# Deepening the expert-routing pipeline by one block (second `permb` buffer, reordered routing stages on four engines) and staging expert inputs through a four-slot ring

A Trainium2 kernel in raw Bass, reviewed for correctness before it was run.

## The reference

~~~python
import numpy as np
import jax
import jax.numpy as jnp
def _softmax(x, axis=-1):
    return jax.nn.softmax(x, axis=axis)
def _gelu(x):
    return jax.nn.gelu(x, approximate=True)
def _silu(x):
    return jax.nn.silu(x)
def _sigmoid(x):
    return jax.nn.sigmoid(x)
def _layernorm(x, axis=-1, eps=1e-05):
    m = jnp.mean(x, axis=axis, keepdims=True)
    v = jnp.var(x, axis=axis, keepdims=True)
    return (x - m) / jnp.sqrt(v + eps)
def _scatter_add(tgt, idx, src, axis=0):
    return tgt.at[idx].add(src)
def _segment_sum(src, seg, n):
    return jax.ops.segment_sum(src, seg, n)
kernel_name = 'mk_flamingo_gated_d1_seqx_r4_7d5304'
def setup_inputs(seed: int=0):
    np.random.seed(seed)
    _w = jnp.asarray
    def _rec_inputs():
        import jax
        import jax.numpy as jnp
        _rk = jax.random.key(seed)
        x = -0.0002928 + 1 * jax.random.normal(jax.random.fold_in(_rk, 1), (16, 128, 256), jnp.float32)
        _lenS = 128 - jax.random.randint(jax.random.fold_in(_rk, 7), (16,), 0, max(1, 128 // 4) + 1, jnp.int32)
        _lenS2 = 128 - jax.random.randint(jax.random.fold_in(_rk, 8), (16,), 0, max(1, 128 // 4) + 1, jnp.int32)
        _ctx_1024P = jax.random.normal(jax.random.fold_in(_rk, 11), (16, 16, 256), jnp.float32)
        _ctx_1024c = jax.random.dirichlet(jax.random.fold_in(_rk, 511), 0.3 * jnp.ones((16,), jnp.float32), (16, 128))
        _ctx_1024t = jnp.einsum('bsk,bkd->bsd', _ctx_1024c, _ctx_1024P)
        _ctx_1024t = _ctx_1024t * jax.lax.rsqrt(jnp.mean(jnp.square(_ctx_1024t)) + 1e-12) * 0.953939
        ctx_1024 = -1.39393e-06 + 0.999914 * (_ctx_1024t + 0.3 * jax.random.normal(jax.random.fold_in(_rk, 611), (16, 128, 256), jnp.float32))
        _g = jax.random.normal(jax.random.fold_in(_rk, 9001), (2, 1), jnp.float32)
        _g = jnp.sign(_g) * jnp.maximum(jnp.abs(_g), 1.0) + (_g == 0) * 1.0
        g_xattn = _g[0]
        g_ffn = _g[1]
        return (x, ctx_1024, g_xattn, g_ffn)
    x, ctx_1024, g_xattn, g_ffn = _rec_inputs()
    def _L0_xattn_setup():
        import jax, jax.numpy as jnp
        import numpy as np
        NUM_HEADS = 16
        key = jax.random.key(seed)
        ks = jax.random.split(key, 8)
        B, S, E = (2, 512, 256)
        std = 0.02
        return {'q': jax.random.normal(ks[0], (B, S, E), dtype=jnp.float32), 'k': jax.random.normal(ks[1], (B, S, E), dtype=jnp.float32), 'v': jax.random.normal(ks[2], (B, S, E), dtype=jnp.float32), 'Wq': jax.random.normal(ks[3], (E, E), dtype=jnp.float32) * std, 'Wk': jax.random.normal(ks[4], (E, E), dtype=jnp.float32) * std, 'Wv': jax.random.normal(ks[5], (E, E), dtype=jnp.float32) * std, 'Wo': jax.random.normal(ks[6], (E, E), dtype=jnp.float32) * std, 'bo': jnp.zeros((E,), dtype=jnp.float32)}
    _L0_xattn_all = _L0_xattn_setup()
    _L0_xattn_in = {k: v for k, v in _L0_xattn_all.items() if k in ('Wq', 'Wk', 'Wv', 'Wo', 'bo')}
    del _L0_xattn_all
    def _L0_ffn_setup():
        import jax, jax.numpy as jnp
        import numpy as np
        DM = 256
        NEXPERTS = 32
        EXPERTSETS = 4
        EXPERTSIZE = 32
        BATCH, SEQ = (4, 512)
        key = jax.random.key(seed)
        k0, k1, k2, k3 = jax.random.split(key, 4)
        scale = 0.02
        x = jax.random.normal(k0, (BATCH, SEQ, DM), jnp.float32)
        controller = jax.random.normal(k1, (DM, NEXPERTS, EXPERTSETS), jnp.float32) * scale
        f1 = jax.random.normal(k2, (DM, NEXPERTS, EXPERTSETS, EXPERTSIZE), jnp.float32) * scale
        bias = jnp.zeros((NEXPERTS, EXPERTSETS, EXPERTSIZE), jnp.float32)
        f2 = jax.random.normal(k3, (NEXPERTS, EXPERTSETS, EXPERTSIZE, DM), jnp.float32) * scale
        return {'x': x, 'controller': controller, 'f1': f1, 'bias': bias, 'f2': f2}
    _L0_ffn_all = _L0_ffn_setup()
    _L0_ffn_in = {k: v for k, v in _L0_ffn_all.items() if k in ('controller', 'f1', 'bias', 'f2')}
    del _L0_ffn_all
    return {'x': x, 'ctx_1024': ctx_1024, 'g_xattn': g_xattn, 'g_ffn': g_ffn, 'L0_xattn_Wq': _L0_xattn_in['Wq'], 'L0_xattn_Wk': _L0_xattn_in['Wk'], 'L0_xattn_Wv': _L0_xattn_in['Wv'], 'L0_xattn_Wo': _L0_xattn_in['Wo'], 'L0_xattn_bo': _L0_xattn_in['bo'], 'L0_ffn_controller': _L0_ffn_in['controller'], 'L0_ffn_f1': _L0_ffn_in['f1'], 'L0_ffn_bias': _L0_ffn_in['bias'], 'L0_ffn_f2': _L0_ffn_in['f2']}
def reference(x, ctx_1024, g_xattn, g_ffn, L0_xattn_Wq, L0_xattn_Wk, L0_xattn_Wv, L0_xattn_Wo, L0_xattn_bo, L0_ffn_controller, L0_ffn_f1, L0_ffn_bias, L0_ffn_f2):
    import jax
    import jax.numpy as jnp
    def _L0_xattn_ref(q, k, v, Wq, Wk, Wv, Wo, bo):
        import jax, jax.numpy as jnp
        import numpy as np
        NUM_HEADS = 16
        B, S, E = q.shape
        H = NUM_HEADS
        D = E // H
        Q = (q @ Wq.T).reshape(B, S, H, D).transpose(0, 2, 1, 3)
        K = (k @ Wk.T).reshape(B, S, H, D).transpose(0, 2, 1, 3)
        V = (v @ Wv.T).reshape(B, S, H, D).transpose(0, 2, 1, 3)
        scores = jnp.einsum('bhsd,bhtd->bhst', Q, K)
        causal = jnp.tril(jnp.ones((S, S), dtype=bool))
        scores = jnp.where(causal, scores, -jnp.inf)
        scores = scores / np.sqrt(D).astype(np.float32)
        attn = jax.nn.softmax(scores, axis=-1)
        out = jnp.einsum('bhst,bhtd->bhsd', attn, V)
        out = out.transpose(0, 2, 1, 3).reshape(B, S, E)
        return out @ Wo.T + bo
    def _L0_ffn_ref(x, controller, f1, bias, f2):
        import jax, jax.numpy as jnp
        import numpy as np
        DM = 256
        NEXPERTS = 32
        EXPERTSETS = 4
        EXPERTSIZE = 32
        BATCH, SEQ = (4, 512)
        B, L, d = x.shape
        t = controller.shape[1]
        g = L // t
        grouped = x.reshape(B, g, t, d)
        logits = jnp.einsum('bgtd,des->bgtes', grouped, controller)
        tie = jnp.linspace(0.0, 1e-06, t, dtype=logits.dtype).reshape(t, 1, 1)
        logits = logits + tie
        perm = (logits == jnp.max(logits, axis=-3, keepdims=True)).astype(x.dtype)
        perm = jax.lax.stop_gradient(perm)
        dispatched = jnp.einsum('bgtd,bgtes->bgesd', grouped, perm)
        inner = jax.nn.relu(jnp.einsum('bgesd,desf->bgesf', dispatched, f1) + bias)
        intermediate = jnp.einsum('bgesf,esfd->bgesd', inner, f2)
        out = jnp.einsum('bgesd,bgtes->bgtd', intermediate, perm)
        return out.reshape(B, L, d)
    x = x + jnp.tanh(g_xattn[0]) * _L0_xattn_ref(_layernorm(x, axis=-1), ctx_1024, ctx_1024, L0_xattn_Wq, L0_xattn_Wk, L0_xattn_Wv, L0_xattn_Wo, L0_xattn_bo)
    x = x + jnp.tanh(g_ffn[0]) * _L0_ffn_ref(_layernorm(x, axis=-1), L0_ffn_controller, L0_ffn_f1, L0_ffn_bias, L0_ffn_f2)
    return x
_drawn_inputs = setup_inputs
def setup_inputs(seed=0):
    import zlib
    import numpy as np
    out = dict(_drawn_inputs(seed))
    spreads = {'L0_xattn_bo': (0.0, 0.1), 'L0_ffn_bias': (0.0, 0.553)}
    factors = {'L0_xattn_Wq': 8.0, 'L0_xattn_Wk': 8.0}
    for name, (base, spread) in spreads.items():
        noise = np.random.default_rng([zlib.crc32(name.encode()), seed]).standard_normal(out[name].shape)
        drawn = base * np.exp(spread * noise) if base else spread * noise
        out[name] = jnp.asarray(drawn.astype(out[name].dtype))
    for name, factor in factors.items():
        out[name] = (out[name] * factor).astype(out[name].dtype)
    return out
~~~

## The kernel before

This version passed the check below.

Parts that the change does not touch are left out, as marked.

~~~python
from contextlib import ExitStack
import concourse.bass as bass
from concourse import mybir
F32 = mybir.dt.float32
F32R = mybir.dt.float32r
I32 = mybir.dt.int32
BF16 = mybir.dt.bfloat16
ALU = mybir.AluOpType
ACT = mybir.ActivationFunctionType
AX_X = mybir.AxisListType.X
P = 128
NB = 16
E = 256
KH = E // P
H = 16
D = E // H
HC = 4
NC = H // HC
DP = 32
VP = 3 * D
NE, NS, F = 32, 4, 32
SLOTS = NE * NS
T = 32
NG = P // T
GROUPS = NB * NG
RING = 4
XC = 4
RSTD_STAGES = 13
EPS = 1e-5
RSQRT_SEED = float(0x5F3759DF)
NEG = -(2.0 ** 100)
def build(nc, x, ctxT, wattn, gbo, ctrl, wexp, constf, out):
    with ExitStack() as ctx:
        def sb(name, shape, dt=F32):
            return ctx.enter_context(nc.sbuf_tensor(name, shape, dt))
        def sem(name):
            return ctx.enter_context(nc.semaphore(name))
        bank = [ctx.enter_context(nc.psum_tensor(f"bank{i}", [P, 512], F32)) for i in range(8)]
        cf = sb("cf", [P, P + HC + P + NG + DP])
        ident = cf[:, 0:P]
        headmask = cf[:, P:P + HC]
        tie = cf[:, P + HC:P + HC + P]
        groupmask = cf[:, P + HC + P:P + HC + P + NG]
        mask = cf[:, P + HC + P + NG:P + HC + P + NG + DP]
        cb = sb("cb", [P, P + HC * DP], BF16)
        identb = cb[:, 0:P]
# ... lines 47 to 63 left out
        xT = sb("xT", [P, KH, P])
        cTh = sb("cTh", [P, 2, KH, P], F32R)
        cTl = sb("cTl", [P, 2, KH, P], F32R)
        cT = sb("cT", [P, 2, KH, P])
        kd = sb("kd", [P, 2, KH, HC, P])
        qz = sb("qz", [P, 2, KH, 2, P])
        va = sb("va", [P, 2, H, VP])
        nmax = sb("nmax", [P, H])
        pr = sb("pr", [P, 2, HC, P])
        pT = sb("pT", [P, 2, HC * P])
        psum = sb("psum", [P, H])
        rsum = sb("rsum", [P, H])
        onTh = sb("onTh", [P, KH, P], F32R)
        onTl = sb("onTl", [P, KH, P], F32R)
        rT = sb("rT", [P, KH, P])
        rh = sb("rh", [P, 4, E], F32R)
        rl = sb("rl", [P, 4, E], F32R)
        lt = sb("lt", [P, P])
        gmax = sb("gmax", [P, NG])
        pc = sb("pc", [P, 2, P])
        permT = sb("permT", [P, NB, P])
        permb = sb("permb", [P, NG, P], F32R)
        routed = sb("routed", [P, KH, GROUPS, SLOTS])
        wx = sb("wx", [P, RING, KH * P + E + 1])
        xe = sb("xe", [P, 2, KH, NS, GROUPS])
        hb = sb("hb", [P, 2, NS, GROUPS])
        yg = sb("yg", [P, 2, KH, NG, SLOTS])
        pg = sb("pg", [P, 2, P])
        ys = sb("ys", [P, 2, NG, E])
        x_loaded = [sem(f"x_loaded{i}") for i in range(NB // XC)]
        consts_loaded = sem("consts_loaded")
        maskb_ready = sem("maskb_ready")
        small_loaded = sem("small_loaded")
        gates_loaded = sem("gates_loaded")
        w_loaded = [sem(f"w_loaded{i}") for i in range(4)]
        ctx_loaded = [sem(f"ctx_loaded{i}") for i in range(2)]
        wx_loaded = [sem(f"wx_loaded{i}") for i in range(RING)]
        stored = sem("stored")
        zeroed = sem("zeroed")
        above_ready = sem("above_ready")
        w_high = sem("w_high")
        w_ready = sem("w_ready")
        dve_step = sem("dve_step")
        act_warm = sem("act_warm")
        stats_ready = sem("stats_ready")
        tanh_ready = sem("tanh_ready")
# ... lines 110 to 134 left out
        av_done = sem("av_done")
        rn_ready = sem("rn_ready")
        rh_ready = sem("rh_ready")
        rl_ready = sem("rl_ready")
        rT_done = sem("rT_done")
        rT_ready = sem("rT_ready")
        lg_done = sem("lg_done")
        lt_ready = sem("lt_ready")
        gmax_ready = sem("gmax_ready")
        perm_ready = sem("perm_ready")
# ... lines 145 to 160 left out
        BS, BT, BO, BK, BQ, BY = bank[0:2], bank[2], bank[3:5], bank[5], bank[6], bank[7]
        XQ = BQ[:, E:2 * E]
        block = ctx.enter_context(nc.Block())
        @block.sync
        def _(sp):
# ... lines 166 to 171 left out
            sp.dma_start(ctrl_sb[:, :, :], ctrl).then_inc(small_loaded, 16)
            for r in range(RING):
                sp.dma_start(wx[:, r], wexp[r]).then_inc(wx_loaded[r], 16)
            with sp.Fori(1, NB // 2) as i:
                b = i * 2
                for k in range(2):
                    sp.wait_ge(c_ready, b + (k - 1))
                    sp.wait_ge(k_done, b + (k - 1))
                    sp.dma_start(cT[:, k], ctxT[b + k]).then_inc(ctx_loaded[k], 16)
            with sp.Fori(1, NE // RING) as i:
                e = i * RING
                for r in range(RING):
                    sp.wait_ge(e_done, e + (r - RING + 1))
                    sp.dma_start(wx[:, r], wexp[e + r]).then_inc(wx_loaded[r], 16)
            with sp.Fori(0, NB // 2) as i:
                b = i * 2
# ... lines 188 to 192 left out
        def _(pool):
# ... lines 194 to 203 left out
            def bias_x(b):
                pool.wait_ge(xn_ready, b + 1)
                pool.tensor_tensor(xs[:, b, :], xs[:, b, :], bo_sb[:, :], ALU.add).then_inc(xb_ready, 1)
            def attend(b, k, first=False, final=False):
                for c in range(NC):
                    pool.wait_ge(p_ready, b * NC + (c + 1))
                    pool.wait_ge(rsum_ready, b * NC + (c + 1))
                    pool.tensor_tensor(pr[:, c % 2], pr[:, c % 2],
                                       rsum[:, c * HC:(c + 1) * HC, None].to_broadcast([P, HC, P]), ALU.mult)\
                        .then_inc(pn_ready, 1)
                    if c == 0 and not first and not final:
                        split_context(1 - k, b + 2)
                    if c == 1 and not final:
                        bias_x(b + 1)
            for k in range(2):
                split_context(k, k + 1)
            pool.wait_ge(bo_ready, 1)
            bias_x(0)
            attend(0, 0, first=True)
            with pool.Fori(0, NB // 2 - 1) as i:
                b = i * 2 + 1
                attend(b, 1)
                attend(b + 1, 0)
            attend(NB - 1, 1, final=True)
            def split_rows(b, k4):
                pool.wait_ge(rh_ready, b + 1)
                pool.tensor_tensor(rl[:, k4], xn[:, k4], rh[:, k4].bitcast(F32), ALU.subtract).then_inc(rl_ready, 1)
            def keep_perm(b, k):
                pool.wait_ge(perm_ready, b + 1)
                pool.tensor_copy(permT[:, b, :], pc[:, k, :]).then_inc(permT_kept, 1)
            for b in range(2):
                split_rows(b, b)
            with pool.Fori(0, NB // 4 - 1) as i:
                b = i * 4
                for k4 in range(4):
                    split_rows(b + (k4 + 2), (k4 + 2) % 4)
                    keep_perm(b + k4, k4 % 2)
            for k4 in range(4):
                if k4 < 2:
                    split_rows(NB - 2 + k4, k4 + 2)
                keep_perm(NB - 4 + k4, k4 % 2)
            pool.wait_ge(permT_kept, NB)
            for k in range(2):
                pool.tensor_copy(pg[:, k, :], permT[:, k, :]).then_inc(pg_ready, 1)
            with pool.Fori(1, NB // 2) as i:
                b = i * 2
                for k in range(2):
                    pool.wait_ge(c_done, b + (k - 1))
                    pool.tensor_copy(pg[:, k, :], permT[:, b + k, :]).then_inc(pg_ready, 1)
        @block.tensor
        def _(pe):
            def transpose_x(b, k):
                for h in range(KH):
                    last = pe.transpose(XQ[:, h * P:(h + 1) * P], xn[:, k, h * P:(h + 1) * P], ident)
                last.then_inc(xT_done, 1)
            def project(dst, weight, src, done):
                for o in range(KH):
                    for i in range(KH):
                        last = pe.matmul(dst[:, o * P:(o + 1) * P], weight[:, i, o * P:(o + 1) * P],
                                         src[:, i, :], start=(i == 0), stop=(i == KH - 1))
                last.then_inc(done, 1)
# ... lines 265 to 270 left out
            def scores(k, c):
                bs = BS[c % 2][:, :].rearrange("p (h t) -> p h t", h=HC)
                for j in range(P // DP):
                    r = slice(j * DP, (j + 1) * DP)
                    pe.matmul(bs[r, :, r], identb[:, r], causal, start=True, stop=False,
                              tile_position=(0, j * DP), skip_group_check=True)
                for j in range(P // DP):
                    r = slice(j * DP, (j + 1) * DP)
                    last = pe.matmul(bs[r, :, 0:(j + 1) * DP], qz[:, k, c // 2, c % 2, r],
                                     kd[:, k, c // 2, :, 0:(j + 1) * DP], start=False, stop=True,
                                     tile_position=(0, j * DP), skip_group_check=True)
                last.then_inc(s_done, 1)
            def transpose_p(c):
# ... lines 284 to 286 left out
            def weigh_v(k, c):
                odd = c % 2
                o = (c // 2) * P
                for j in range(HC):
                    last = pe.matmul(BO[k][j * DP:(j + 1) * DP, o:o + P], va[:, k, c * HC + j, D * (1 - odd):][:, 0:DP],
                                     pT[:, c % 2, j * P:(j + 1) * P], start=(odd == 0), stop=(odd == 1),
                                     tile_position=(0, j * DP), skip_group_check=True)
                last.then_inc(av_done, 1)
            def attend(b, k, first=False, second=False, third=False, final=False):
                for c in range(NC):
                    n = b * NC + c
                    if c == 0:
                        pe.wait_ge(q_ready, b + 1)
                        pe.wait_ge(k_ready, b + 1)
                    if not first or c >= 2:
                        pe.wait_ge(p_ready, n - 1)
                    scores(k, c)
                    if not first or c == 3:
                        if c == 0 or c == 3:
                            pe.wait_ge(pT_ready_dve, 2 * b + (0 if c == 0 else 1))
                        else:
                            pe.wait_ge(pT_ready_act, 2 * b + (c - 2))
                        if c == 3:
                            pe.wait_ge(v_ready, b + 1)
                            if not first and not second:
                                pe.wait_ge(onTl_ready, b - 1)
                        weigh_v(k if c == 3 else 1 - k, (c - 3) % NC)
                    if not first or c >= 2:
                        pe.wait_ge(pn_ready, n - 1)
                        transpose_p((c - 2) % NC)
                    if c == 0 and not final:
                        pe.wait_ge(c_high, b + 2)
                        pe.wait_ge(v_ready, b + 1)
                        project(BK, wk, cT[:, 1 - k], k_done)
                    if c == 1 and not first and not second:
                        pe.wait_ge(onTl_ready, b - 1)
                        if not third:
# ... lines 324 to 350 left out
            pe.wait_ge(above_ready, 2)
            attend(0, 0, first=True)
            pe.wait_ge(w_ready, 2)
            attend(1, 1, second=True)
            attend(2, 0, third=True)
            with pe.Fori(1, (NB - 1) // 2) as i:
                b = i * 2 + 1
                attend(b, 1)
                attend(b + 1, 0)
            attend(NB - 1, 1, final=True)
            pe.wait_ge(pT_ready_dve, 2 * NB)
            weigh_v(1, 1)
# ... lines 363 to 365 left out
            pe.wait_ge(x1_ready, NB - 2)
            project_rows(BY, onTh, onTl, WO, y_done)
            pe.wait_ge(pT_ready_act, 2 * NB - 1)
            weigh_v(1, 2)
            pe.wait_ge(pn_ready, NB * NC)
            transpose_p(3)
            pe.wait_ge(pT_ready_act, 2 * NB)
            weigh_v(1, 3)
            pe.wait_ge(onTl_ready, NB)
            pe.wait_ge(x1_ready, NB - 1)
            project_rows(BY, onTh, onTl, WO, y_done)
            BR, BL, BP = bank[0], bank[1], bank[2]
            BD = ((bank[3], bank[4]), (bank[5], bank[6]))
            def transpose_r(k4):
                for h in range(KH):
                    last = pe.transpose(BR[:, h * P:(h + 1) * P], xn[:, k4, h * P:(h + 1) * P], ident)
                last.then_inc(rT_done, 1)
            def logits():
                for h in range(KH):
                    last = pe.matmul(BL[:, 0:P], ctrl_sb[:, h, :], rT[:, h, :], start=(h == 0), stop=(h == KH - 1))
                last.then_inc(lg_done, 1)
            def route(b, k4, first=False, early=False, left=NB):
                k = k4 % 2
                pe.wait_ge(perm_ready, b + 1)
                if not first:
                    pe.wait_ge(pm_ready, b)
                pe.transpose(BP[:, 0:P], pc[:, k, :], ident).then_inc(pm_done, 1)
                if left > 1:
                    pe.wait_ge(rT_ready, b + 2)
                    pe.wait_ge(lt_ready, b + 1)
                    logits()
                if left > 2:
                    pe.wait_ge(rn_ready, b + 3)
                    transpose_r((k4 + 2) % 4)
                pe.wait_ge(pm_ready, b + 1)
                pe.wait_ge(rl_ready, b + 1)
                if not early:
                    pe.wait_ge(d_kept, b - 1)
                for h in range(KH):
                    for q, part in enumerate((rh, rl)):
                        last = pe.matmul(BD[k][h][:, :], part[:, k4, h * P:(h + 1) * P],
                                         permb[:, :, :].rearrange("p g s -> p (g s)"), start=(q == 0), stop=(q == 1))
                last.then_inc(d_done, 1)
            pe.wait_ge(small_loaded, 16)
            pe.wait_ge(rn_ready, 1)
            transpose_r(0)
            pe.wait_ge(rT_ready, 1)
            logits()
            pe.wait_ge(rn_ready, 2)
            transpose_r(1)
            for b in range(4):
                route(b, b, first=(b == 0), early=(b < 2))
            with pe.Fori(1, (NB - 4) // 4) as i:
                b = i * 4
                for k4 in range(4):
                    route(b + k4, k4)
            for k4 in range(4):
                route(NB - 4 + k4, k4, left=4 - k4)
            BH, BE = bank[0:2], bank[2:4]
            def expert_in(k4):
                k = k4 % 2
                for s in range(NS):
                    for h in range(KH):
                        last = pe.matmul(BH[k][s * F:(s + 1) * F, 0:GROUPS],
                                         wx[:, k4, h * P + s * F:h * P + (s + 1) * F], xe[:, k, h, s, :],
                                         start=(h == 0), stop=(h == KH - 1), tile_position=(0, s * F))
                last.then_inc(h_done, 1)
            def expert_out(k4):
                k = k4 % 2
                for h in range(KH):
                    last = pe.matmul(BE[k][:, h * E:(h + 1) * E], wx[:, k4, KH * P + h * P:KH * P + (h + 1) * P],
                                     hb[:, k].rearrange("p s g -> p (s g)"), start=True, stop=True)
                last.then_inc(e_done, 1)
            def expert(e, k4, loads, first=False, final=False):
                if not final:
                    pe.wait_ge(wx_loaded[(k4 + 1) % 4], loads)
                    pe.wait_ge(xe_ready, e + 2)
                    if not first:
                        pe.wait_ge(h_ready, e)
                    expert_in((k4 + 1) % 4)
                pe.wait_ge(h_ready, e + 1)
                if not isinstance(e, int) or e >= 2:
                    pe.wait_ge(e_kept, e - 1)
                expert_out(k4)
            pe.wait_ge(d_kept, NB)
            pe.wait_ge(wx_loaded[0], 16)
            pe.wait_ge(xe_ready, 1)
            expert_in(0)
            for e in range(4):
                expert(e, e, 16 if e < 3 else 32, first=(e == 0))
            with pe.Fori(1, (NE - 4) // 4) as i:
                e = i * 4
                for k4 in range(4):
                    expert(e + k4, k4, e * 4 + (16 if k4 < 3 else 32))
            for k4 in range(4):
                expert(NE - 4 + k4, k4, 16 * (NE // 4), final=(k4 == 3))
            BY2, BC = (bank[4:6], bank[6:8]), bank[0:2]
            def transpose_y(k):
                for g in range(NG):
                    for h in range(KH):
                        o = (g % 2) * E + h * P
                        last = pe.transpose(BY2[k][g // 2][:, o:o + P], yg[:, k, h, g, :], ident)
                last.then_inc(yT_done, 1)
            def combine(b, k, early=False, final=False):
                if not final:
                    pe.wait_ge(yg_ready, b + 2)
# ... lines 472 to 475 left out
                pe.wait_ge(pg_ready, b + 1)
                if not early:
                    pe.wait_ge(yo_ready, b - 1)
                for g in range(NG):
                    last = pe.matmul(BC[k][g * T:(g + 1) * T, 0:E], pg[:, k, g * T:(g + 1) * T],
                                     ys[:, k, g, :], start=True, stop=True, tile_position=(0, g * T))
                last.then_inc(c_done, 1)
            pe.wait_ge(e_kept, NE)
            pe.wait_ge(yg_ready, 1)
            transpose_y(0)
            combine(0, 0, early=True)
            combine(1, 1, early=True)
            with pe.Fori(1, (NB - 2) // 2) as i:
                b = i * 2
                for k in range(2):
                    combine(b + k, k)
            combine(NB - 2, 0)
            combine(NB - 1, 1, final=True)
        @block.scalar
        def _(act):
# ... lines 496 to 517 left out
            def context_high(k):
                act.activation(cTh[:, k], cT[:, k], ACT.Copy).then_inc(c_high, 1)
            def softmax(b, k, loads=None, first=False, second=False, final=False):
                for c in range(NC):
                    n = b * NC + c
                    if not first or c >= 2:
                        act.wait_ge(pT_done, n - 1)
                    if c < 2 and not first:
                        keep_pT(c)
                    act.wait_ge(max_ready, n + 1)
# ... lines 528 to 531 left out
                    last.then_inc(p_ready, 1)
                    if c == 0 and loads is not None:
                        act.wait_ge(ctx_loaded[k], loads)
                        context_high(k)
# ... lines 536 to 538 left out
                    if c == 3:
                        if not final:
                            act.wait_ge(v_done, b + 2)
                            keep_v(1 - k)
                        if not first:
                            act.wait_ge(av_done, b * NC)
                            if not second:
# ... lines 546 to 556 left out
            keep_v(0)
            softmax(0, 0, 32, first=True)
            softmax(1, 1, 32, second=True)
            softmax(2, 0, 48)
            with act.Fori(1, NB // 2 - 2) as i:
# ... lines 562 to 565 left out
            softmax(NB - 2, 0)
            softmax(NB - 1, 1, final=True)
            act.wait_ge(pT_done, NB * NC - 1)
            keep_pT(0)
            act.wait_ge(pT_done, NB * NC)
            keep_pT(1)
            act.wait_ge(av_done, NB * NC)
            act.wait_ge(y_done, NB - 1)
            keep_onT(1)
            def keep_r():
                act.activation(rT[:, :, :], bank[0][:, 0:E].rearrange("p (h t) -> p h t", h=KH), ACT.Copy)\
                    .then_inc(rT_ready, 1)
            def keep_d(b, k):
                act.wait_ge(d_done, b + 1)
                for h in range(KH):
                    last = act.activation(routed[:, h, bass.ds(b * NG, NG), :],
                                          bank[3 + 2 * k + h][:, :].rearrange("p (g s) -> p g s", g=NG), ACT.Copy)
                last.then_inc(d_kept, 1)
            def rows_high(b, k4):
                act.wait_ge(rn_ready, b + 1)
                act.activation(rh[:, k4], xn[:, k4], ACT.Copy).then_inc(rh_ready, 1)
            def route(b, k4, left=NB):
                if left > 2:
                    rows_high(b + 2, (k4 + 2) % 4)
                    act.wait_ge(rT_done, b + 3)
                    keep_r()
                keep_d(b, k4 % 2)
            for b in range(2):
                rows_high(b, b)
                act.wait_ge(rT_done, b + 1)
                keep_r()
            with act.Fori(0, NB // 4 - 1) as i:
                b = i * 4
                for k4 in range(4):
                    route(b + k4, k4)
            for k4 in range(4):
                route(NB - 4 + k4, k4, left=4 - k4)
            with act.Fori(0, NE // 2) as i:
                e = i * 2
                for k in range(2):
                    act.wait_ge(e_done, e + (k + 1))
                    act.activation(routed[:, :, :, bass.ds((e + k) * NS, NS)],
                                   bank[2 + k][:, :].rearrange("p (h s g) -> p h g s", h=KH, s=NS), ACT.Copy)\
                        .then_inc(e_kept, 1)
            with act.Fori(0, NB // 2) as i:
                b = i * 2
                for k in range(2):
                    act.wait_ge(yT_done, b + (k + 1))
                    for q in range(2):
                        last = act.activation(ys[:, k, 2 * q:2 * q + 2, :],
                                              bank[4 + 2 * k + q][:, :].rearrange("p (g e) -> p g e", g=2), ACT.Copy)
                    last.then_inc(ys_ready, 1)
        @block.vector
        def _(dve):
            steps = [0]
            def step(ins):
                steps[0] += 1
                ins.then_inc(dve_step, 1)
            def rstd(stage, lo, hi):
                m, q, v, y, t = mv[:, lo:hi, 0], mv[:, lo:hi, 1], ve[:, lo:hi], rs[:, lo:hi], nt[:, lo:hi]
                if stage > 0:
                    dve.wait_ge(dve_step, steps[0])
                if stage == 0:
                    dve.tensor_tensor(m, stats[:, lo:hi, 1], stats[:, lo:hi, 4], ALU.add)
                    dve.tensor_tensor(q, stats[:, lo:hi, 1], stats[:, lo:hi, 4], ALU.subtract)
                    step(dve.tensor_tensor(v, stats[:, lo:hi, 2], stats[:, lo:hi, 5], ALU.add))
                elif stage == 1:
                    dve.tensor_scalar(m, m, 0.5, None, ALU.mult)
                    dve.tensor_scalar(v, v, 1.0 / E, EPS, ALU.mult, ALU.add)
                    step(dve.tensor_tensor(q, q, q, ALU.mult))
                elif stage == 2:
                    step(dve.scalar_tensor_tensor(v, q, 0.25, v, ALU.mult, ALU.add))
                elif stage == 3:
                    dve.tensor_scalar(y.bitcast(I32), v.bitcast(I32), -0.5, RSQRT_SEED, ALU.mult, ALU.add)
                    step(dve.tensor_scalar(q, v, -0.5, None, ALU.mult))
                elif stage % 3 == 1:
                    step(dve.tensor_tensor(t, q, y, ALU.mult))
                elif stage % 3 == 2:
                    step(dve.tensor_tensor(t, t, y, ALU.mult))
                else:
# ... lines 646 to 658 left out
            rstd_ready()
            for stage in range(RSTD_STAGES):
                rstd(stage, 0, XC)
            rstd_ready()
            def split_weight(m):
# ... lines 664 to 666 left out
                dve.tensor_tensor(wl[:, m], w[:, 2 + m], wh[:, m].bitcast(F32), ALU.subtract).then_inc(w_ready, 1)
            def normalize(b, k, ready):
                dve.tensor_scalar(xn[:, k, :], xs[:, b, :], mv[:, b, 0:1], rs[:, bass.ds(b, 1)],
                                  ALU.subtract, ALU.mult).then_inc(ready, 1)
            def keep_k(k, h):
                return dve.tensor_tensor(kd[:, k, h], BK[:, None, h * P:(h + 1) * P].to_broadcast([P, HC, P]),
                                         headmask[:, :, None].to_broadcast([P, HC, P]), ALU.mult)
            def keep_x(b):
                dve.wait_ge(xT_done, b + 1)
# ... lines 676 to 686 left out
            def keep_pT(c):
                dve.tensor_copy(pT[:, c % 2, :], BT[:, :]).then_inc(pT_ready_dve, 1)
            def attend(b, k, first=False, second=False, last_but_one=False, final=False, rows=None):
                late = not first and not second
                for c in range(NC):
                    n = b * NC + c
                    dve.wait_ge(s_done, n + 1)
                    dve.tensor_reduce(nmax[:, c * HC:(c + 1) * HC], BS[c % 2][:, :].rearrange("p (j t) -> p j t", j=HC),
                                      AX_X, ALU.max, negate=True).then_inc(max_ready, 1)
                    if rows is not None:
                        rstd(3 * c, *rows)
                    if not first or c >= 1:
                        inverse_sums(n - 1, (c - 1) % NC)
                    if rows is not None:
                        rstd(3 * c + 1, *rows)
                    if c == 0 and late:
# ... lines 703 to 709 left out
                    if c == 1 and not final:
                        keep_k(1 - k, 1).then_inc(k_ready, 1)
                        keep_x(b + 1)
                    if rows is not None:
                        rstd(3 * c + 2, *rows)
                    if first:
                        statistics(XC + c, XC + c + 1)
                    if second:
                        statistics(2 * XC + 2 * c, 2 * XC + 2 * (c + 1))
                    if c == 2 and late:
# ... lines 720 to 723 left out
                        dve.bn_stats(stats[:, b - 2, :], xs[:, b - 2, :]).then_inc(stats_ready, 1)
                    if c == 3 and rows is not None:
                        rstd(RSTD_STAGES - 1, *rows)
                    if c == 3 and not final and not last_but_one:
                        normalize(b + 2, 0, xn_ready)
            normalize(0, 0, xn_ready)
            dve.wait_ge(consts_loaded, 16)
            dve.wait_ge(k_done, 1)
# ... lines 732 to 734 left out
            split_weight(0)
            normalize(1, 0, xn_ready)
            dve.wait_ge(gates_loaded, 16)
            dve.wait_ge(tanh_ready, 1)
            dve.tensor_scalar(bo_sb[:, :], bo_sb[:, :], tg[:, 0:1], None, ALU.mult).then_inc(bo_ready, 1)
            split_weight(1)
            attend(0, 0, first=True)
            rstd_ready()
            attend(1, 1, second=True, rows=(XC, 2 * XC))
            rstd_ready()
            attend(2, 0)
            attend(3, 1, rows=(2 * XC, NB))
            rstd_ready()
            with dve.Fori(2, (NB - 2) // 2) as i:
                b = i * 2
                for k in range(2):
                    attend(b + k, k)
            attend(NB - 2, 0, last_but_one=True)
            dve.wait_ge(stats_ready, NB - 3)
            attend(NB - 1, 1, final=True, rows=(0, NB - 3))
            inverse_sums(NB * NC - 1, NC - 1)
            low_part(NB - 2, 0)
# ... lines 757 to 760 left out
                dve.wait_ge(x1_ready, b + 1)
                dve.bn_stats(stats[:, b, :], xs[:, b, :]).then_inc(stats_ready, 1)
            finish_attention(NB - 2)
            rstd_ready()
            normalize(0, 0, rn_ready)
            low_part(NB - 1, 1)
            for b in range(1, 3):
                normalize(b, b, rn_ready)
            finish_attention(NB - 1)
            lg = lt[:, :].rearrange("p (g t) -> p g t", g=NG)
            def add_ramp(b):
                dve.wait_ge(lg_done, b + 1)
                dve.tensor_tensor(lt[:, :], bank[1][:, 0:P], tie, ALU.add).then_inc(lt_ready, 1)
            def pick(b, k, early):
                dve.wait_ge(lt_ready, b + 1)
                dve.tensor_reduce(gmax[:, :], lg, AX_X, ALU.max).then_inc(gmax_ready, 1)
                dve.wait_ge(gmax_ready, b + 1)
                if not early:
                    dve.wait_ge(permT_kept, b - 1)
                dve.tensor_tensor(pc[:, k, :].rearrange("p (g t) -> p g t", g=NG), lg,
                                  gmax[:, :, None].to_broadcast([P, NG, T]), ALU.is_equal).then_inc(perm_ready, 1)
            def spread(b):
                dve.wait_ge(pm_done, b + 1)
                dve.tensor_tensor(permb[:, :, :], bank[2][:, None, 0:P].to_broadcast([P, NG, P]),
                                  groupmask[:, :, None].to_broadcast([P, NG, P]), ALU.mult).then_inc(pm_ready, 1)
            def route(b, k4, early=False, left=NB, stages=()):
                spread(b)
                for stage in stages[:2]:
                    rstd(stage, NB - 3, NB)
                if left > 1:
                    add_ramp(b + 1)
                if left > 3:
                    normalize(b + 3, (k4 + 3) % 4, rn_ready)
                for stage in stages[2:]:
                    rstd(stage, NB - 3, NB)
                if left > 1:
                    pick(b + 1, (k4 + 1) % 2, early)
            add_ramp(0)
            pick(0, 0, True)
            dve.wait_ge(stats_ready, NB)
            for b in range(4):
                route(b, b, early=(b == 0), stages=range(4 * b, min(4 * b + 4, RSTD_STAGES)))
            rstd_ready()
            with dve.Fori(1, (NB - 4) // 4) as i:
                b = i * 4
                for k4 in range(4):
                    route(b + k4, k4)
            for k4 in range(4):
                route(NB - 4 + k4, k4, left=4 - k4)
            def stage(e, k):
                dve.tensor_copy(xe[:, k].rearrange("p h s g -> p h g s"),
                                routed[:, :, :, bass.ds(e * NS, NS)]).then_inc(xe_ready, 1)
            def hidden(e, k4, loads=None, early=False, left=NE):
                k = k4 % 2
                if not early:
                    dve.wait_ge(e_done, e - 1)
                dve.wait_ge(wx_loaded[k4], loads)
                dve.wait_ge(h_done, e + 1)
                for s in range(NS):
                    r = slice(s * F, (s + 1) * F)
                    last = dve.tensor_scalar(hb[r, k, s, :], bank[k][r, 0:GROUPS], wx[r, k4, KH * P + E:],
                                             0.0, ALU.add, ALU.max)
                last.then_inc(h_ready, 1)
                if left > 2:
                    stage(e + 2, k)
            dve.wait_ge(d_kept, NB)
            stage(0, 0)
            stage(1, 1)
            dve.wait_ge(zeroed, 3)
            for e in range(4):
                hidden(e, e, 16, early=(e < 2))
            with dve.Fori(1, NE // 4 - 1) as i:
                e = i * 4
                for k4 in range(4):
                    hidden(e + k4, k4, i * 16 + 16)
            for k4 in range(4):
                hidden(NE - 4 + k4, k4, 16 * (NE // 4), left=4 - k4)
            def stage_y(b, k):
                dve.tensor_copy(yg[:, k], routed[:, :, bass.ds(b * NG, NG), :]).then_inc(yg_ready, 1)
            def finish(b, k):
                dve.wait_ge(c_done, b + 1)
                dve.scalar_tensor_tensor(xs[:, b, :], bank[k][:, 0:E], tg[:, 1:2], xs[:, b, :], ALU.mult, ALU.add)\
                    .then_inc(yo_ready, 1)
            dve.wait_ge(e_kept, NE)
            stage_y(0, 0)
            stage_y(1, 1)
            for k in range(2):
                dve.wait_ge(yT_done, k + 1)
                stage_y(k + 2, k)
# ... lines 850 to 858 left out
def constants():
    import numpy as np
    rows = np.arange(P)
    ident = np.eye(P, dtype=np.float32)
    heads = ((rows[:, None] // D) % HC == np.arange(HC)[None, :]).astype(np.float32)
    step = np.arange(T, dtype=np.float32) * (np.float32(1e-6) / np.float32(T - 1))
    ramp = np.broadcast_to(np.tile(step, NG)[None, :], (P, P))
    groups = (rows[:, None] // T == np.arange(NG)[None, :]).astype(np.float32)
    mask = np.where(np.arange(DP)[None, :] <= rows[:, None] % DP, 0.0, NEG).astype(np.float32)
    return np.concatenate([ident, heads, ramp, groups, mask], axis=1)
def kernel(**inputs):
# ... lines 870 to 876 left out
    wo = a["L0_xattn_Wo"].T.reshape(KH, NC // KH, HC, D, E).transpose(0, 2, 1, 3, 4).reshape(E, E)
    f1 = a["L0_ffn_f1"].reshape(KH, P, NE, NS * F).transpose(2, 1, 0, 3).reshape(NE, P, KH * NS * F)
    f2 = a["L0_ffn_f2"].reshape(NE, NS * F, E)
    laid = {
        "x": a["x"],
# ... lines 882 to 884 left out
        "ctrl": halves(a["L0_ffn_controller"].reshape(E, SLOTS)),
        "wexp": _np.concatenate([f1, f2, a["L0_ffn_bias"].reshape(NE, NS * F, 1)], axis=2),
        "constf": constants(),
    }
    nc = _bacc.Bacc("TRN2", target_bir_lowering=False, num_devices=1)
    arrays, args = {}, []
    for name, v in laid.items():
        v = _np.ascontiguousarray(v)
        arrays[f"in_{name}_dram"] = v
        args.append(nc.dram_tensor(f"in_{name}_dram", v.shape, _mybir.dt.from_np(v.dtype), kind="ExternalInput").ap())
    args.append(nc.dram_tensor("out_0_dram", (NB, P, E), F32, kind="ExternalOutput").ap())
# ... lines 896 to 899 left out
~~~

## The change

The change runs the routing phase one block further ahead. The transpose and expansion of block b+1's permutation are issued before block b's dispatch matmuls, so the tensor engine need not wait for the vector engine between them. `permb` gets two slots, and normalisation, row splitting, logits and picks each move one block earlier. The expert phase gets a four-slot `xe`, so inputs are staged three experts ahead.

~~~diff
--- before.py
+++ after.py
@@ -81,12 +81,12 @@
         lt = sb("lt", [P, P])
         gmax = sb("gmax", [P, NG])
         pc = sb("pc", [P, 2, P])
         permT = sb("permT", [P, NB, P])
-        permb = sb("permb", [P, NG, P], F32R)
+        permb = sb("permb", [P, 2, NG, P], F32R)
         routed = sb("routed", [P, KH, GROUPS, SLOTS])
         wx = sb("wx", [P, RING, KH * P + E + 1])
-        xe = sb("xe", [P, 2, KH, NS, GROUPS])
+        xe = sb("xe", [P, RING, KH, NS, GROUPS])
         hb = sb("hb", [P, 2, NS, GROUPS])
         yg = sb("yg", [P, 2, KH, NG, SLOTS])
         pg = sb("pg", [P, 2, P])
         ys = sb("ys", [P, 2, NG, E])
@@ -230,18 +230,18 @@
                 pool.tensor_tensor(rl[:, k4], xn[:, k4], rh[:, k4].bitcast(F32), ALU.subtract).then_inc(rl_ready, 1)
             def keep_perm(b, k):
                 pool.wait_ge(perm_ready, b + 1)
                 pool.tensor_copy(permT[:, b, :], pc[:, k, :]).then_inc(permT_kept, 1)
-            for b in range(2):
+            for b in range(3):
                 split_rows(b, b)
             with pool.Fori(0, NB // 4 - 1) as i:
                 b = i * 4
                 for k4 in range(4):
-                    split_rows(b + (k4 + 2), (k4 + 2) % 4)
                     keep_perm(b + k4, k4 % 2)
+                    split_rows(b + (k4 + 3), (k4 + 3) % 4)
             for k4 in range(4):
-                if k4 < 2:
-                    split_rows(NB - 2 + k4, k4 + 2)
+                if k4 < 1:
+                    split_rows(NB - 1, 3)
                 keep_perm(NB - 4 + k4, k4 % 2)
             pool.wait_ge(permT_kept, NB)
             for k in range(2):
                 pool.tensor_copy(pg[:, k, :], permT[:, k, :]).then_inc(pg_ready, 1)
@@ -383,39 +383,48 @@
             def logits():
                 for h in range(KH):
                     last = pe.matmul(BL[:, 0:P], ctrl_sb[:, h, :], rT[:, h, :], start=(h == 0), stop=(h == KH - 1))
                 last.then_inc(lg_done, 1)
-            def route(b, k4, first=False, early=False, left=NB):
-                k = k4 % 2
+            def spread(b, k, first=False):
                 pe.wait_ge(perm_ready, b + 1)
                 if not first:
                     pe.wait_ge(pm_ready, b)
                 pe.transpose(BP[:, 0:P], pc[:, k, :], ident).then_inc(pm_done, 1)
+            def route(b, k4, early=False, left=NB):
+                k = k4 % 2
                 if left > 1:
-                    pe.wait_ge(rT_ready, b + 2)
-                    pe.wait_ge(lt_ready, b + 1)
+                    spread(b + 1, 1 - k)
+                if left > 2:
+                    pe.wait_ge(rT_ready, b + 3)
+                    pe.wait_ge(lt_ready, b + 2)
                     logits()
-                if left > 2:
-                    pe.wait_ge(rn_ready, b + 3)
-                    transpose_r((k4 + 2) % 4)
+                if left > 3:
+                    pe.wait_ge(rn_ready, b + 4)
+                    transpose_r((k4 + 3) % 4)
                 pe.wait_ge(pm_ready, b + 1)
                 pe.wait_ge(rl_ready, b + 1)
                 if not early:
                     pe.wait_ge(d_kept, b - 1)
                 for h in range(KH):
                     for q, part in enumerate((rh, rl)):
                         last = pe.matmul(BD[k][h][:, :], part[:, k4, h * P:(h + 1) * P],
-                                         permb[:, :, :].rearrange("p g s -> p (g s)"), start=(q == 0), stop=(q == 1))
+                                         permb[:, k, :, :].rearrange("p g s -> p (g s)"), start=(q == 0), stop=(q == 1))
                 last.then_inc(d_done, 1)
             pe.wait_ge(small_loaded, 16)
-            pe.wait_ge(rn_ready, 1)
-            transpose_r(0)
-            pe.wait_ge(rT_ready, 1)
-            logits()
-            pe.wait_ge(rn_ready, 2)
-            transpose_r(1)
+            for b in range(2):
+                pe.wait_ge(rn_ready, b + 1)
+                if b > 0:
+                    pe.wait_ge(rT_ready, b)
+                transpose_r(b)
+                pe.wait_ge(rT_ready, b + 1)
+                if b > 0:
+                    pe.wait_ge(lt_ready, b)
+                logits()
+            pe.wait_ge(rn_ready, 3)
+            transpose_r(2)
+            spread(0, 0, first=True)
             for b in range(4):
-                route(b, b, first=(b == 0), early=(b < 2))
+                route(b, b, early=(b < 2))
             with pe.Fori(1, (NB - 4) // 4) as i:
                 b = i * 4
                 for k4 in range(4):
                     route(b + k4, k4)
@@ -426,9 +435,9 @@
                 k = k4 % 2
                 for s in range(NS):
                     for h in range(KH):
                         last = pe.matmul(BH[k][s * F:(s + 1) * F, 0:GROUPS],
-                                         wx[:, k4, h * P + s * F:h * P + (s + 1) * F], xe[:, k, h, s, :],
+                                         wx[:, k4, h * P + s * F:h * P + (s + 1) * F], xe[:, k4, h, s, :],
                                          start=(h == 0), stop=(h == KH - 1), tile_position=(0, s * F))
                 last.then_inc(h_done, 1)
             def expert_out(k4):
                 k = k4 % 2
@@ -584,14 +593,14 @@
             def rows_high(b, k4):
                 act.wait_ge(rn_ready, b + 1)
                 act.activation(rh[:, k4], xn[:, k4], ACT.Copy).then_inc(rh_ready, 1)
             def route(b, k4, left=NB):
-                if left > 2:
-                    rows_high(b + 2, (k4 + 2) % 4)
-                    act.wait_ge(rT_done, b + 3)
+                if left > 3:
+                    rows_high(b + 3, (k4 + 3) % 4)
+                    act.wait_ge(rT_done, b + 4)
                     keep_r()
                 keep_d(b, k4 % 2)
-            for b in range(2):
+            for b in range(3):
                 rows_high(b, b)
                 act.wait_ge(rT_done, b + 1)
                 keep_r()
             with act.Fori(0, NB // 4 - 1) as i:
@@ -778,29 +787,33 @@
                 if not early:
                     dve.wait_ge(permT_kept, b - 1)
                 dve.tensor_tensor(pc[:, k, :].rearrange("p (g t) -> p g t", g=NG), lg,
                                   gmax[:, :, None].to_broadcast([P, NG, T]), ALU.is_equal).then_inc(perm_ready, 1)
-            def spread(b):
+            def spread(b, k):
                 dve.wait_ge(pm_done, b + 1)
-                dve.tensor_tensor(permb[:, :, :], bank[2][:, None, 0:P].to_broadcast([P, NG, P]),
+                dve.tensor_tensor(permb[:, k, :, :], bank[2][:, None, 0:P].to_broadcast([P, NG, P]),
                                   groupmask[:, :, None].to_broadcast([P, NG, P]), ALU.mult).then_inc(pm_ready, 1)
             def route(b, k4, early=False, left=NB, stages=()):
-                spread(b)
+                if left > 1:
+                    spread(b + 1, (k4 + 1) % 2)
                 for stage in stages[:2]:
                     rstd(stage, NB - 3, NB)
-                if left > 1:
-                    add_ramp(b + 1)
-                if left > 3:
-                    normalize(b + 3, (k4 + 3) % 4, rn_ready)
+                if left > 2:
+                    add_ramp(b + 2)
+                if left > 4:
+                    normalize(b + 4, k4, rn_ready)
                 for stage in stages[2:]:
                     rstd(stage, NB - 3, NB)
-                if left > 1:
-                    pick(b + 1, (k4 + 1) % 2, early)
-            add_ramp(0)
-            pick(0, 0, True)
+                if left > 2:
+                    pick(b + 2, k4 % 2, early)
+            for b in range(2):
+                add_ramp(b)
+                pick(b, b, True)
+            normalize(3, 3, rn_ready)
+            spread(0, 0)
             dve.wait_ge(stats_ready, NB)
             for b in range(4):
-                route(b, b, early=(b == 0), stages=range(4 * b, min(4 * b + 4, RSTD_STAGES)))
+                route(b, b, stages=range(4 * b, min(4 * b + 4, RSTD_STAGES)))
             rstd_ready()
             with dve.Fori(1, (NB - 4) // 4) as i:
                 b = i * 4
                 for k4 in range(4):
@@ -820,13 +833,13 @@
                     r = slice(s * F, (s + 1) * F)
                     last = dve.tensor_scalar(hb[r, k, s, :], bank[k][r, 0:GROUPS], wx[r, k4, KH * P + E:],
                                              0.0, ALU.add, ALU.max)
                 last.then_inc(h_ready, 1)
-                if left > 2:
-                    stage(e + 2, k)
+                if left > 3:
+                    stage(e + 3, (k4 + 3) % 4)
             dve.wait_ge(d_kept, NB)
-            stage(0, 0)
-            stage(1, 1)
+            for e in range(3):
+                stage(e, e)
             dve.wait_ge(zeroed, 3)
             for e in range(4):
                 hidden(e, e, 16, early=(e < 2))
             with dve.Fori(1, NE // 4 - 1) as i:
~~~

## The check

The check is the build for the chip, then a run in the instruction-level simulator with its race detector on. The run must end, and the outputs must be finite and agree with the reference within bounds. The ways it can end:

A. it passes
B. a data race: two accesses to the same memory (SBUF, PSUM or DRAM) that nothing orders, a PSUM bank conflict among them
C. a semaphore race: a wait that different increments can meet, or an increment or clear that is not ordered with a wait and can change what the wait sees
D. deadlock or hang: instructions wait on each other for ever, whether the build finds the cycle, the simulator stops, or the run times out
E. NaN or inf turns up in an output or on the way
F. wrong values: finite, but they differ from the reference by more than the check allows
G. a read of memory that was never written or still holds another tile's data, or an access out of bounds
H. the build refuses the kernel: no space, an operand or instruction that the hardware rules do not allow, or a check of the builder such as low-precision accumulation
I. the chip stops the program with an error

## The review, before the run

**Counts and liveness.** With NB = 16:
- `normalize` covers rows 0–2 before routing, row 3 in the prologue, and b+4 for b = 0..11.
- PE `transpose_r` covers 0–2, then b+3 for b = 0..12.
- `logits` covers 0–1, then 2..15. `spread` covers 0, then 1..15.
- ACT `rows_high` covers 0–2, then 3..15. Pool `split_rows` covers 0–2, 3..14, then 15.

All totals reach 16. Walking the prologue and steady state finds no cycle. `pick(b+2)` needs `keep_perm(b)`, which follows `split_rows(b+2)`. That needs `keep_d(b-2)` and `normalize(b+2)`, which come earlier.

**PSUM.**
- Bank 0: `transpose_r(b+3)` follows `rT_ready >= b+3`. Safe.
- Bank 1: `logits(b+2)` follows `lt_ready >= b+2`. Safe.
- Bank 2: PE `spread(b+1)` waits `pm_ready >= b+1`, so the DVE read of block b has finished. Safe.
- Banks 3–6: `d_kept >= b-1`, unchanged. Safe.

**`permb`.** DVE `spread(b+1)` overwrites the slot read by the dispatch of b-1. It waits `pm_done >= b+2`, signalled by a PE transpose issued after that dispatch. Safe.

**`pc`.** `pick(b+2)` reuses row b's slot. `pm_done >= b+2` covers the PE read, and `permT_kept >= b+1` covers Pool. Safe.

**`rT`, `rh`, `rl`.** `keep_r` follows a transpose queued behind the previous logits. `rows_high(b+3)` follows `keep_d(b-1)`, and `split_rows(b+3)` follows that through `rh_ready`. Safe.

**`lt`, `gmax`.** `add_ramp(1)` now follows `pick(0)` directly. `lg_done >= 2` proves only `lt_ready >= 1`, so the write-after-read rests on DVE program order. This is probably accepted.

**`xe`.** `stage(e+3)` overwrites expert e-1's slot after `h_done >= e+1`. `xe_ready` counts and slot numbers agree. Safe.

**Space.** The growth is 2 KiB for `permb` and 4 KiB for `xe` per partition. The visible buffers total roughly 162,000 bytes, under the about 208 KiB that the Trainium skill's SBUF page gives as usable. Some allocations are not shown.

**`xn`, the place that deserves least trust.** Previously `normalize(b + 3, (k4 + 3) % 4, rn_ready)` replaced row b-1. `pm_done >= b+1` came from a PE transpose queued behind route(b-1)'s `pe.wait_ge(rl_ready, b + 1)`. That proved Pool had finished `split_rows(b-1)`.

Now `normalize(b + 4, k4, rn_ready)` replaces row b itself. The PE transpose behind `pm_done >= b+2` sits at the top of route(b), before that route waits for `rl_ready >= b+1`. The old proof therefore no longer reaches row b.

For b ≥ 1 another path saves it. `pick(b+1)` in the preceding DVE route waits `permT_kept >= b`, and Pool queues `split_rows(b)` ahead of `keep_perm(b-1)`.

For b = 0 that path is absent. Both prologue picks pass `early=True`, so they skip `permT_kept`. Before `normalize(4, 0)` writes `xn[:, 0]`, DVE's routing waits are:
- `lg_done` 1, 2 and 3
- its own `lt_ready`, `gmax_ready`, `stats_ready` and `dve_step`
- `pm_done` 1 and 2

Behind these stand PE waits on `rn_ready`, `rT_ready`, `lt_ready`, `perm_ready` and `pm_ready`, and ACT's `keep_r` chain. ACT's `rows_high` read of row 0 is covered by `rT_ready`, and the PE read is covered by queue order.

None of these waits depends on Pool's `rl_ready` or `permT_kept`. PE first waits `rl_ready >= 1` after `logits` of block 2 and `transpose_r(3)`. DVE's first `permT_kept` wait is in `pick(2)`, after the normalisation.

`split_rows(0, 0)` reads `xn[:, k4]` on Pool while DVE may write row 4 into the same bytes. The usual timing gap is large, so values would probably be right, but no semaphore orders the pair. A happens-before detector should report a write against an unordered read.

**Numerics.** The arithmetic is unchanged. `rstd` for rows 13–15 finishes at b = 3, and row 13 is first normalised at b = 9.

Chances: A 15%, B 74%, C 2%, D 3%, E 0.5%, F 2%, G 0.5%, H 2.5%, I 0.5%.

Forecast: B

## The result

The version failed with a data race.

~~~text
RaceCondition: Single-core race (core 0)
WRITE(lt) without proper synchronization with prior op READ(lt) which is DVE instruction #374, but this WRITE is only synchronized with DVE instructions through #373.
Prior Instruction I-2732 : DVE TensorTensor wait:S[gmax_ready]>=1 out=[dt.float32@pc_set:[[256, 128], [1, 128]]] in=[dt.float32@lt_set:[[128, 128], [1, 128]], dt.float32@gmax_set:[[4, 128], [1, 4], [0, 32]]] op=AluOpType.is_equal  update:S[perm_ready]++1
Current Instruction I-2734 : DVE TensorTensor wait:S[lg_done]>=2 out=[dt.float32@lt_set:[[128, 128], [1, 128]]] in=[dt.float32@bank1_set:[[512, 128], [1, 128]], dt.float32@cf_set+132:[[296, 128], [1, 128]]] op=AluOpType.add  update:S[lt_ready]++1
~~~

## The repair

A later version passed the same check. Against the failing version:

~~~diff
--- before.py
+++ after.py
@@ -794,24 +794,27 @@
                                   groupmask[:, :, None].to_broadcast([P, NG, P]), ALU.mult).then_inc(pm_ready, 1)
             def route(b, k4, early=False, left=NB, stages=()):
                 if left > 1:
                     spread(b + 1, (k4 + 1) % 2)
                 for stage in stages[:2]:
                     rstd(stage, NB - 3, NB)
                 if left > 2:
                     add_ramp(b + 2)
                 if left > 4:
+                    dve.wait_ge(rl_ready, b + 1)
                     normalize(b + 4, k4, rn_ready)
                 for stage in stages[2:]:
                     rstd(stage, NB - 3, NB)
                 if left > 2:
                     pick(b + 2, k4 % 2, early)
             for b in range(2):
+                if b > 0:
+                    dve.wait_ge(perm_ready, b)
                 add_ramp(b)
                 pick(b, b, True)
             normalize(3, 3, rn_ready)
             spread(0, 0)
             dve.wait_ge(stats_ready, NB)
             for b in range(4):
                 route(b, b, stages=range(4 * b, min(4 * b + 4, RSTD_STAGES)))
             rstd_ready()
             with dve.Fori(1, (NB - 4) // 4) as i:
~~~

## Which parts matter

Each of these was run through the same check:

- only the part of the repair at lines 803 to 803 (from `normalize(b + 4, k4, rn_ready)`) of the failing version: failed with a data race, as before
- only the part of the repair at lines 809 to 809 (from `add_ramp(b)`) of the failing version: failed with a data race ("RaceCondition: Single-core race (core 0) / WRITE(xn) without proper synchronization with prior op READ(xn) which is Pool instruction #110, but this WRITE is only synchronized with Pool instructions through #109. / Prior Instruction I-299 :  PL TensorTensor wait:S[rh_ready]>=1 out=[dt.float32r@rl_set:[[1024, 128], [1, 256]]] in=[dt.float32@xn_set:[[1024, 128], [1, 256]], dt.float32@rh_set:[[1024, 128], [1, 256]]] op=AluOpType.subtract  update:S[rl_ready]++1")

## Why

**The reported fault.** The new DVE prologue runs `add_ramp(b)` and `pick(b, b, True)` back to back for b = 0 and 1. There is only one `lt` buffer.

On DVE the order is:
1. `add_ramp(0)` writes `lt`.
2. `pick(0)` reduces `lt` into `gmax`.
3. `pick(0)` waits `gmax_ready >= 1` and reads `lt` again in the `is_equal`. This is the prior instruction in the message.
4. `add_ramp(1)` waits `lg_done >= 2` and overwrites `lt`. This is the current instruction.

The `is_equal` increments `perm_ready`, and step 4 has no path from that increment. The second `lg_done` comes from PE's `logits()` for block 1. That call stands behind `pe.wait_ge(rT_ready, b + 1)` and `pe.wait_ge(lt_ready, b)`, and `lt_ready >= 1` proves only that step 1 finished. PE's first wait on `perm_ready` is in `spread(0, 0, first=True)`, which comes after both prologue `logits()` calls.

DVE's own wait on `gmax_ready` proves the reduce. By code order the reduce is #373 and the `is_equal` is #374, which matches "only synchronized with DVE instructions through #373". The detector does not accept DVE program order for this pair.

**Why the old version passed.** The old `route(b)` called `spread(b)`, waiting `pm_done >= b+1`, before `add_ramp(b + 1)`. PE signals `pm_done` with a transpose that waits `perm_ready >= b+1`, so the `is_equal` of block b was proved complete. The new steady state keeps this: `spread(b + 1, ...)` precedes `add_ramp(b + 2)`. Only the new prologue has two `add_ramp`/`pick` pairs with no `spread` between them.

**A second race behind it.** `normalize(b + 4, k4, rn_ready)` overwrites the `xn` slot of row b. Pool reads that slot in `split_rows(b, ...)`, which signals `rl_ready`. The `pm_done >= b+2` that DVE has seen comes from a PE transpose at the top of PE's `route(b)`, before that route's `pe.wait_ge(rl_ready, b + 1)`.

For b = 0 nothing else reaches Pool. Both prologue picks are early, and `pick(2)`, the first to wait on `permT_kept`, follows the normalisation.

**What the repair does.**
- The wait `dve.wait_ge(perm_ready, b)` for b = 1, before `add_ramp(1)`, orders the `lt` write after the `is_equal` of block 0. It also orders the later `gmax` write of `pick(1)` after that same read.
- The wait `dve.wait_ge(rl_ready, b + 1)` before `normalize(b + 4, ...)` orders the `xn` write after Pool's read of the same row.

Each wait names the increment that the reading instruction itself makes, so each is a real ordering edge.

**What the part runs decide.** With only the `xn` wait, the run fails as before. With only the `lt` wait, it fails on `xn`. The Pool instruction named there waits `rh_ready >= 1`, so it is `split_rows(0, 0)`. Both together pass, so both parts are needed.

**Not settled.** Whether the `rl_ready` wait is needed for b ≥ 1 is not shown, because the run stopped at row 0. By the code, `permT_kept >= b` in the preceding route's `pick(b+1)` already covers those rows; a version that waits only for b = 0 is not run. Whether the failing version's outputs would have been wrong is also not shown.

## On a chip

For the reported `lt` race nothing shown proves harm: the Trainium skill's page "VectorE: DVE Perf Modes" measures stale data for a same-engine read after write without a semaphore, while this pair is a write after a read, which it does not measure. The hidden `xn` race lies between two engines that the skill's overview calls independent processors. By the code it could make `rl` wrong if Pool ran late enough, though no run shows that happening.

## The review in hindsight

The letter was right, but the race given as the ground for it was not the first one reported. The `xn` analysis holds. A part run with the `lt` race repaired failed on a write of `xn` against the read it named, `split_rows(0, 0)`. The printed message does not show the writing instruction; by the code it is the write of row 4. The review's tracing of why b = 0 lacks cover is sound.

The first fault was found and then dismissed: "`lg_done >= 2` proves only `lt_ready >= 1`, so the write-after-read rests on DVE program order. This is probably accepted." The fact is correct. What was assumed without checking is that same-engine order counts.

The kernel itself argues against that. `pick` makes DVE wait on its own `lt_ready` and `gmax_ready`, and `rstd` waits on its own `dve_step` between stages. Those waits mostly guard reads after writes, so they are a warning rather than proof. The stronger sign is the old order: `spread(b)` always stood between the `is_equal` and the next `add_ramp`, so the passing version never relied on program order for `lt`. Asking what had ordered the pair before the change would have shown that it had lost its wait.

## What to carry to other kernels

When a pipeline is deepened, ask for every reused buffer which wait ordered the reuse before, and whether that wait still stands between the reader and the new writer. Check the prologue apart from the steady state: here the loop body kept an ordering path for both buffers and the unrolled start lacked one. This detector reports a write after a read even within the Vector engine, so program order there does not close the question. In these runs the tool named one race at a time, so trace the remaining buffers after repairing the first.
